# A change to a kernel

A Trainium2 kernel in raw Bass. Each change is traced through the code before it is run; then its result is given, and at the end why.

## The kernel

This version passes the check below. Parts that the changes do not touch are left out, as marked.

~~~python
def build(nc, a, out):
    import concourse.bass as bass
    from concourse import mybir
    from contextlib import ExitStack
    fp32, f32r, i32 = mybir.dt.float32, mybir.dt.float32r, mybir.dt.int32
    ALU, ACT, AX = mybir.AluOpType, mybir.ActivationFunctionType, mybir.AxisListType
    P = 128
    N, C = a["x"].shape
    E = a["src"].shape[0]
    NX = a["L0_ffn_Wr"].shape[1]
    KC = C // P
    TPC = 4
    CH = TPC * P
    NCH = -(-N // CH)
    ET = -(-E // P)
    GT = 4
    GE = GT * P
    NG = -(-E // GE)
    GB = -(-NG // P)
    GW = GB * P
    AW = N + P
# ... lines 22 to 24 left out
    def nodes(c):
        return min(CH, N - c * CH)
# ... lines 27 to 35 left out
    def sem(name):
        return top.enter_context(nc.semaphore(name))
    def sb(ctx, name, shape, dt=fp32):
        return ctx.enter_context(nc.sbuf_tensor(name, shape, dt))
    def ps(ctx, name, shape):
        return ctx.enter_context(nc.psum_tensor(name, shape, fp32))
    def rows(dram, c):
        for j, k, r in groups(c):
            lo = c * CH + j * P
            yield j, k, r, dram[lo:lo + k * r, :].rearrange("(k p) n -> p k n", p=r)
    def passes(x, w):
        return [(x[0], w[0]), (x[0], w[1]), (x[1], w[0])]
# ... lines 48 to 52 left out
    with top:
# ... lines 54 to 80 left out
        w1 = [sb(convs, f"w1_{i}", [P, KC, C]) for i in range(2)]
        w2 = [sb(convs, f"w2_{i}", [P, KC, C]) for i in range(2)]
        b1_all = [sb(convs, f"b1_{i}", [P, C]) for i in range(2)]
        agg = sb(convs, "agg", [P, KC, AW])
        z_stats = sb(convs, "z_stats", [P, KC, NCH, 6])
        edges = ExitStack()
        src_col = sb(edges, "src_col", [P, GT * GW], i32)
        rel_col = sb(edges, "rel_col", [P, GT * GW])
        ew_col = sb(edges, "ew_col", [P, GT * GW])
# ... lines 90 to 96 stand in the diff
                    v = agg[:, 0, i * GB * GE:(i + 1) * GB * GE]
                    return (v if dt == fp32 else v.bitcast(dt)).rearrange("p (b e) -> p b e", e=GE)
                assert 5 * GB * GE <= AW
                raw = {"src": in_agg(0, i32), "dst": in_agg(1, i32), "ew": in_agg(2)}
                src_f, dst_f = in_agg(3), in_agg(4)
                group_min = sb(s, "group_min", [P, GB])
                group_max = sb(s, "group_max", [P, GB])
                span = sb(s, "span", [P, 1])
# ... lines 105 to 112 stand in the diff
                H = [sb(s, f"a_h{i}", [P, TPC, C]) for i in range(3)]
                ST = [sb(s, f"a_st{i}", [P, TPC, 6]) for i in range(2)]
                pT = [ps(s, f"a_pt{i}", [P, KC * CH]) for i in range(2)]
                pH = [ps(s, f"a_ph{i}", [P, TPC, C]) for i in range(2)]
# ... lines 117 to 121 left out
                turned, evac, prod = sem("a_turned"), sem("a_evac"), sem("a_prod")
# ... lines 123 to 127 left out
                idx = sem("idx")
                base_p, turn_p, par_p = sem("base_p"), sem("turn_p"), sem("par_p")
                turn_a, par_v = sem("turn_a"), sem("par_v")
                base_st, base_ld = sem("base_st"), sem("base_ld")
                SRC, DST, MIN, MAX = 1, 2, 3, 4
# ... lines 133 to 146 stand in the diff
                full_blocks, last_groups, last_edges = NG // P, E // GE - (NG // P) * P, E % GE
                n_index = 1 + bool(last_groups) + bool(last_edges)
                with nc.Block() as block:
                    @block.sync
                    def _(g):
                        def load(c):
                            if c >= 3:
                                g.wait_ge(cent_a, c - 2)
                                g.wait_ge(cent_v, c - 2)
                            for j, k, r, d in rows(a["x"], c):
                                g.dma_start(X[c % 3][0:r, j:j + k, :], d).then_inc(x_in[c % 3], 16)
                        load(0)
                        load(1)
                        for i in range(NCH + 4):
                            c = i - 4
                            if 0 <= c < NCH:
                                g.wait_ge(rect, c + 1)
                                for j, k, r, d in rows(h_dram[0], c):
                                    g.dma_start(d, H[c % 3][0:r, j:j + k, :]).then_inc(h_out[c % 3], 16)
                            if i + 2 < NCH:
                                load(i + 2)
                        for c in range(NCH - 3, NCH):
                            g.wait_ge(h_out[c % 3], dma_value(c, 3))
                        g.nop()
                    @block.gpsimd
                    def _(g):
# ... lines 173 to 183 left out
                        for n, dram, landed in (("src", a["src"], src_in), ("dst", a["dst"], dst_in),
                                                ("ew", a["edge_weight"], ew_in)):
                            lo = full_blocks * P * GE
                            g.dma_start(raw[n][:, 0:full_blocks, :],
                                        dram[0:lo].rearrange("(b p e) -> p b e", p=P, e=GE)).then_inc(landed, 16)
                            if last_groups:
                                g.dma_start(raw[n][0:last_groups, GB - 1, :],
                                            dram[lo:lo + last_groups * GE].rearrange("(p e) -> p e", e=GE)).then_inc(landed, 16)
                            if last_edges:
                                lo += last_groups * GE
                                g.dma_start(raw[n][last_groups:last_groups + 1, GB - 1, 0:last_edges],
                                            dram[lo:E].rearrange("(p e) -> p e", p=1)).then_inc(landed, 16)
                                if n == "dst":
                                    need = GE - last_edges
                                    g.dma_start(raw[n][last_groups:last_groups + 1, GB - 1, last_edges:GE],
                                                dram[E - need:E].rearrange("(p e) -> p e", p=1)).then_inc(landed, 16)
# ... lines 200 to 205 left out
                        for layer in range(2):
                            for i, n in enumerate(("g", "b", "be", "m", "v")):
                                w = NX * KC
                                g.dma_start(prow[layer][w * i:w * (i + 1), :],
                                            a[f"L0_ffn_{n}{layer + 1}"].rearrange("e (m p) -> (e m) p", p=P)).then_inc(par_in, 16)
                        g.wait_ge(turn_a, NT)
# ... lines 212 to 215 left out
                    def _(g):
                        def weight(t, n, l, landed):
                            g.dma_start(t[:, :, :], a[f"L0_gnn_c{l + 1}_{n}"].rearrange("(k p) n -> p k n", p=P)).then_inc(landed, 16)
# ... lines 219 to 227 left out
                        for i in range(NCH + 4):
                            c = i - 2
                            if 0 <= c < NCH:
                                g.wait_ge(turned, c + 1)
                                if c >= 2:
                                    g.wait_ge(prod, c - 1)
                                nn = nodes(c)
                                g.activation(YT[c % 2][:, :, 0:nn],
                                             pT[c % 2][:, :].rearrange("p (k n) -> p k n", k=KC)[:, :, 0:nn],
                                             ACT.Copy).then_inc(evac, 1)
# ... lines 238 to 260 left out
                            if i == I_BASE:
# ... lines 262 to 264 left out
                                g.dma_start(base_row[:, :], base_dram.rearrange("(o b) p -> o (b p)", o=1)).then_inc(base_ld, 16)
                            if I_TURN <= i < I_TURN + NT:
                                what, bs = turns[i - I_TURN]
                                dstbuf = {"src": src_col, "ew": ew_col, "dst": rel_col}[what]
                                g.wait_ge(turn_p, i - I_TURN + 1)
# ... lines 270 to 275 left out
                    def _(g):
                        for n in ("src", "dst", "ew"):
                            g.memset(raw[n][:, GB - 1, :], 0).then_inc(clear, 1)
                        for i in range(NCH + 4):
                            c = i - 1
                            if 0 <= c < NCH:
                                if c >= 2:
                                    g.wait_ge(turned, c - 1)
                                if len(tiles(c)) == TPC:
                                    j, r = tiles(c)[TPC - 1]
                                    g.tensor_scalar(Y[c % 2][0:r, j, :], X[c % 3][0:r, j, :], mv_of(c)[0:r, j, 0:1], None,
                                                    ALU.subtract).then_inc(cent_v, 1)
# ... lines 288 to 293 left out
                            if 0 <= c < NCH:
                                g.wait_ge(prod, c + 1)
# ... lines 296 to 325 left out
                            if i == I_INDEX:
# ... lines 327 to 332 left out
                                g.tensor_reduce(group_min[:, :], dst_f[:, :, :], AX.X, ALU.min).then_inc(idx, 1)
                                g.tensor_reduce(group_max[:, :], dst_f[:, :, :], AX.X, ALU.max).then_inc(idx, 1)
                            if i == I_REL:
                                g.wait_ge(idx, MAX)
                                for e in range(GB):
                                    g.tensor_scalar(dst_f[:, e, :], dst_f[:, e, :], group_min[:, e:e + 1], None,
                                                    ALU.subtract).then_inc(idx, 1)
                                g.tensor_tensor(group_max[:, :], group_max[:, :], group_min[:, :], ALU.subtract).then_inc(idx, 1)
                                g.wait_ge(idx, REL + 1)
                                g.tensor_reduce(span[:, :], group_max[:, :], AX.X, ALU.max).then_inc(idx, 1)
                            if i == I_BASE:
# ... lines 344 to 346 left out
                                g.tensor_reduce(span[0:1, :], flat[0:1, 0:P], AX.X, ALU.max).then_inc(idx, 1)
                                g.wait_ge(idx, SPAN_ALL)
# ... lines 349 to 383 stand in the diff
                    def _(g):
                        g.wait_ge(init, 2)
                        for i in range(NCH + 4):
                            c = i - 2
                            if 0 <= c < NCH:
# ... lines 389 to 395 left out
                                if I_TURN <= c + 1 < I_TURN + NT:
                                    g.wait_ge(turn_a, c + 1 - I_TURN + 1)
# ... lines 398 to 405 left out
                            if 0 <= c < NCH:
# ... lines 407 to 417 left out
                                ins.then_inc(prod, 1)
# ... lines 419 to 432 left out
                            if I_TURN <= i < I_TURN + NT:
# ... lines 434 to 438 left out
                                for n, gb in enumerate(bs):
                                    for j in range(GT):
                                        ins = g.transpose(side[:, (n * GT + j) * P:(n * GT + j + 1) * P],
                                                          srcbuf[:, gb, j * P:(j + 1) * P], ident[:, :])
                                ins.then_inc(turn_p, 1)
                            if i == I_PAR:
                                g.wait_ge(evac, i - 2)
                                g.wait_ge(par_in, 16 * N_PAR)
# ... lines 447 to 471 stand in the diff
                far_idx = sb(s, f"{t}_idx", [P, 1], i32)
                rel_w = sb(s, f"{t}_rel", [P, GT * GW])
                rel_e, ew_e = sb(s, f"{t}_rel_e", [P, 1]), sb(s, f"{t}_ew_e", [P, 1])
                base_f = sb(s, f"{t}_base_f", [1, GW])
                base_w = sb(s, f"{t}_base_w", [1, GW], i32)
                def take(g, name):
                    g.wait_ge(far_sem[name], 1)
                    g.sem_clear(far_sem[name])
# ... lines 480 to 491 left out
                with nc.Block() as block:
                    @block.gpsimd
                    def _(g):
                        for e in range(ET):
                            col = e % GT * GW + e // GT
                            if e >= R:
                                g.wait_ge(g_mm, E0 + e - R + 1)
                            g.indirect_dma_start(G[e % R][:, :], None, h_dram[layer], bass.IndirectOffsetOnAxis(
                                ap=src_col[:, col:col + 1], axis=0)).then_inc(ga[e % R], 16)
                        g.wait_ge(g_mm, E0 + ET)
                        def tile(q, j):
                            g.tensor_copy(far_idx[:, :], src_col[:, bass.ds(q + j * GW, 1)]).then_inc(far_sem["idx"], 1)
                            take(g, "idx")
                            gathered = far_sem["gathered"]
                            g.indirect_dma_start(G[0][:, :], None, h_dram[layer], bass.IndirectOffsetOnAxis(
                                ap=far_idx[:, :], axis=0)).then_inc(gathered, 16)
                            g.wait_ge(gathered, 16)
                            g.dma_reset(range(gathered.num, gathered.num + 1))
                            g.sem_clear(gathered)
                            g.sem_inc(far_sem["landed"], 1)
                            take(g, "added")
                        turns(g, tile=tile)
# ... lines 514 to 544 stand in the diff
                            take(g, "onehot")
# ... lines 546 to 572 stand in the diff
                                g.wait_ge(g_mm, E0 + e - RO + 1)
# ... lines 574 to 616 stand in the diff
                        def start():
                            done(g.tensor_copy(rel_w[:, :], rel_col[:, :]))
                            done(g.tensor_copy(base_f[:, :], base_row[:, :]))
                        def window():
                            done(g.tensor_scalar(rel_w[:, :], rel_w[:, :], float(P), None, ALU.subtract))
                            done(g.tensor_scalar(base_f[:, :], base_f[:, :], float(P), float(N), ALU.add, ALU.min))
                            done(g.tensor_copy(base_w[:, :], base_f[:, :]))
                        def tile(q, j):
                            done(g.tensor_copy(rel_e[:, :], rel_w[:, bass.ds(q + j * GW, 1)]))
                            done(g.tensor_copy(ew_e[:, :], ew_col[:, bass.ds(q + j * GW, 1)]))
                            g.tensor_scalar(OH[0][:, :], lane[:, :], rel_e[:, :], ew_e[:, :], ALU.is_equal,
# ... lines 628 to 655 stand in the diff
            for m in range(KC):
                ins = g.bn_aggr(mv[:, m, :], stats[:, m, :, :].rearrange("p c s -> p (c s)"))
            ins.then_inc(bn_ag, 1)
            if b2 is not None:
                g.wait_ge(bn_ag, n + 1)
                g.tensor_tensor(mv[:, :, 0], mv[:, :, 0], b2, ALU.add).then_inc(bn_t, 1)
# ... lines 662 to 665 left out
            g.tensor_tensor(scale[:, :], mv[:, :, 1], conv_cols(layer, which), ALU.mult).then_inc(bn_t, 1)
            g.wait_ge(bn_t, at + 2)
            g.tensor_tensor(mv[:, :, 0], mv[:, :, 0], scale[:, :], ALU.mult).then_inc(bn_t, 1)
            g.wait_ge(bn_t, at + 3)
            g.tensor_tensor(shift[:, :], conv_cols(layer, which + 1), mv[:, :, 0], ALU.subtract).then_inc(bn_t, 1)
            at += 4
            if b2 is not None:
                g.wait_ge(bn_t, at)
                g.tensor_tensor(mv[:, :, 0], b2, scale[:, :], ALU.mult).then_inc(bn_t, 1)
                g.wait_ge(bn_t, at + 1)
                g.tensor_tensor(shift[:, :], shift[:, :], mv[:, :, 0], ALU.add).then_inc(bn_t, 1)
# ... lines 677 to 686 left out
        def tail_scalar(g, layer, sc1, sh1, mv, after_pair=None):
            norm_scalar(g, 2 * layer, mv[0])
            g.wait_ge(bn_t, bn_after[2 * layer])
# ... lines 690 to 694 left out
        def tail_vector(g, layer, stats, sc1, sh1, mv):
            norm_vector(g, 2 * layer, layer, 1, mv[0], z_stats, sc1, sh1, conv_cols(layer, 0))
            for n, (c0, chunks, lo, hi) in enumerate(PAIRS):
                for m in range(KC):
                    g.wait_ge(c_u, KC * (NP * layer + n) + m + 1)
# ... lines 700 to 702 left out
            g.wait_ge(c_us, KC * NP * (layer + 1))
            norm_vector(g, 2 * layer + 1, layer, 3, mv[1], stats, sc2, sh2)
        def second_layer():
            with ExitStack() as s:
                w1h, w1l = (sb(s, f"b_w1_{n}", [P, KC, C], f32r) for n in ("hi", "lo"))
# ... lines 708 to 711 left out
                V = [sb(s, f"b_v{i}", [P, KC, CH]) for i in range(2)]
                VH = [sb(s, f"b_vh{i}", [P, KC, CH], f32r) for i in range(3)]
                VL = [sb(s, f"b_vl{i}", [P, KC, CH], f32r) for i in range(3)]
# ... lines 715 to 720 stand in the diff
                    def _(g):
                        for c in range(NCH):
                            g.wait_ge(b_rect, c + 1)
                            for j, k, r, d in rows(h_dram[1], c):
                                g.dma_start(d, H[c % 3][0:r, j:j + k, :]).then_inc(h_out[c % 3], 16)
                        for c in range(NCH - 3, NCH):
                            g.wait_ge(h_out[c % 3], dma_value(c, 3))
                        g.nop()
                    @block.gpsimd
                    def _(g):
                        for c in range(NCH):
                            lo = c * CH
                            g.wait_ge(b_v, c + 1)
# ... lines 734 to 740 stand in the diff
                            c = i
                            if c < NCH:
                                nn, lo = nodes(c), c * CH
                                if c >= 2:
                                    g.wait_ge(b_vl, c - 1)
                                for m in range(KC):
                                    ins = g.activation(V[c % 2][:, m, 0:nn], agg[:, m, lo:lo + nn], ACT.Relu,
                                                       bias=sh2[:, m:m + 1], scale=sc2[:, m:m + 1])
                                ins.then_inc(b_v, 1)
                            c = i - 3
                            if 0 <= c < NCH:
                                g.wait_ge(b_bias, c + 1)
                                for j, k, r in groups(c):
                                    v = H[c % 3][0:r, j:j + k, :]
                                    ins = g.activation(v, v, ACT.Relu)
# ... lines 756 to 763 stand in the diff
                            if 0 <= c < NCH:
                                nn = nodes(c)
                                g.wait_ge(b_v, c + 1)
                                if c >= 3:
                                    g.wait_ge(b_prod, c - 2)
                                g.tensor_copy(VH[c % 3][:, :, 0:nn], V[c % 2][:, :, 0:nn]).then_inc(b_vh, 1)
                                g.wait_ge(b_vh, c + 1)
                                g.tensor_tensor(VL[c % 3][:, :, 0:nn], V[c % 2][:, :, 0:nn],
                                                VH[c % 3][:, :, 0:nn].bitcast(fp32), ALU.subtract).then_inc(b_vl, 1)
                            c = i - 3
                            if 0 <= c < NCH:
                                g.wait_ge(b_prod, c + 1)
                                if c >= 3:
                                    g.wait_ge(h_out[c % 3], dma_value(c - 3, 3))
                                for j, k, r in groups(c):
                                    ins = g.tensor_tensor(
                                        H[c % 3][0:r, j:j + k, :], pH[c % 2][0:r, j:j + k, :],
                                        b1_all[1][0:r, :].unsqueeze(1).broadcast_to([r, k, C]), ALU.add)
# ... lines 782 to 788 stand in the diff
                                g.wait_ge(b_bias, c - 1)
                            pairs = passes((VH[c % 3], VL[c % 3]), (w1h, w1l))
                            for j, r in tiles(c):
                                for n, (x, w) in enumerate(pairs):
                                    for k in range(KC):
                                        ins = g.matmul(pH[c % 2][0:r, j, :], x[:, k, j * P:j * P + r], w[:, k, :],
                                                       start=n == 0 and k == 0, stop=n == 2 and k == KC - 1)
                            ins.then_inc(b_prod, 1)
        def last_norms():
            with ExitStack() as s:
# ... lines 799 to 802 left out
                with nc.Block() as block:
                    @block.sync
                    def _(g):
                        for n, (c0, chunks, lo, hi) in enumerate(PAIRS):
                            g.wait_ge(c_u, KC * (NP + n + 1))
                            for c in chunks:
                                g.dma_start(u_cols(c), agg[:, :, c * CH:c * CH + nodes(c)]).then_inc(u_st[c > 0], 16)
                                if c == 0:
                                    for j, k, r, d in rows(a["x"], 0):
                                        g.dma_start(xr[0:r, j:j + k, :], d).then_inc(f_xin, 16)
                                    g.wait_ge(u_st[0], 16)
                                    g.dma_start(u[:, :, 0:nodes(0)], u_cols(0)).then_inc(f_uin, 16)
                                    for i in range(WB):
                                        g.dma_start(wst[i][:, :, :], ffn_weight(i)).then_inc(f_wld[i], 16)
                        g.wait_ge(u_st[1], 16 * (NCH - 1))
                        g.nop()
                    @block.scalar
                    def _(g):
                        tail_scalar(g, 1, sc1, sh1, mv)
                    @block.vector
                    def _(g):
                        tail_vector(g, 1, stats, sc1, sh1, mv)
                        for i in range(WB):
                            g.wait_ge(f_wld[i], 16)
                        g.wait_ge(f_xin, 16 * len(groups(0)))
                        g.wait_ge(f_uin, 16)
                        g.memset(ones_row[0:1, 0:1], 1.0)
        def experts():
            with ExitStack() as s:
# ... lines 832 to 874 left out
                f_hi, f_full, f_lo = ([sem(f"f_{n}{i}") for i in range(2)] for n in ("hi", "full", "lo"))
                f_acc = sem("f_acc")
                f_out = [sem(f"f_out{i}") for i in range(2)]
                def prep(i, step):
                    c, e = divmod(i, NX)
                    if step in ("logits", "gate", "bias_turn", "bias", "residual"):
                        first = {"logits": 0, "gate": 1, "bias_turn": None, "bias": 2, "residual": None}[step]
# ... lines 882 to 891 left out
                with nc.Block() as block:
                    @block.sync
                    def _(g):
# ... lines 895 to 923 left out
                    def _(g):
                        g.memset(gT[:, :].bitcast(fp32), 0.0).then_inc(f_clr, 1)
                        g.memset(bo3[:, :].bitcast(fp32), 0.0).then_inc(f_clr, 1)
                    @block.scalar
                    def _(g):
# ... lines 929 to 940 left out
                        def residual(c):
                            nn = nodes(c)
# ... lines 943 to 953 left out
                        def turn(c):
                            nn = nodes(c)
# ... lines 956 to 979 left out
                        def hidden(l, p, q):
                            c, e = divmod(q, NX)
                            nn = nodes(c)
# ... lines 983 to 1030 left out
                    def _(g):
# ... lines 1032 to 1092 left out
                        def turn(c):
                            nn = nodes(c)
# ... lines 1095 to 1126 left out
                        def bias_turn(c):
                            nn = nodes(c)
# ... lines 1129 to 1137 left out
                        def hidden(l, q):
                            nn = nodes(q // NX)
# ... lines 1140 to 1188 left out
                    def _(g):
# ... lines 1190 to 1204 left out
                        def logits(c):
                            nn = nodes(c)
# ... lines 1207 to 1231 left out
                        def wide(o, w, xh, xl, e, nn, done):
# ... lines 1233 to 1237 left out
                            ins.then_inc(done, 1)
                        prep_rows(0)
                        turn(0)
                        for i in range(NS + 2):
# ... lines 1242 to 1279 left out
                            if i >= 2:
# ... lines 1281 to 1288 left out
                                for j, r in tiles(c):
                                    for n, (x, w) in enumerate(((hhi[1][b], whi["Wo"]), (hhi[1][b], wlo["Wo"]), (hlo[1][b], whi["Wo"]))):
                                        for k in range(KC):
                                            ins = g.matmul(p3[0:r, j, :], x[:, k, j * P:j * P + r], w[:, e, k, :],
                                                           start=n == 0 and k == 0, stop=n == 2 and k == KC - 1)
# ... lines 1294 to 1301 stand in the diff
        experts()
def kernel(**inputs):
# ... lines 1304 to 1317 left out
~~~

## The check

Each version is built for the chip and then run in the instruction-level simulator with its race detector on. The run must end, and the outputs must be finite and agree with the reference within bounds. A version can fail by a data race, a semaphore race, a deadlock, NaN or inf, wrong values, a read of memory that it has not written, or a refusal by the build. The simulator fills memory that was never written with NaN and refuses most reads of bytes that still belong to an earlier tile. The race detector takes semaphore waits and drains, with what follows from them, as order. Queue order serves between TensorE's matmuls and transposes, except in the row-tile case below; on another engine it does not order a compute instruction's write after an earlier compute instruction's read, whatever the distance. It also counts as data races, when nothing orders them, two engines on one PSUM bank and 32-partition quadrant, reads included; two matmuls from different row tiles of one tiling mode into one bank and quadrant; and two Pool instructions in which different Q7 cores both read or both write the same 16 partitions, the cores being counted from each operand's start partition. A wait on an engine's compute instruction covers its earlier compute instructions. Most reads of SBUF or PSUM bytes last written under another tensor's name are refused, padding included.

## Change 1, to the kernel above

~~~diff
--- before.py
+++ after.py
@@ -90,7 +90,6 @@
         base_row = sb(edges, "base_row", [1, GW], i32)
         lane = sb(edges, "lane", [P, P])
         far = sb(edges, "far", [1, 1], i32)
-        whole_row = sb(edges, "whole_row", [1, GW], i32)
         def first_layer():
             with ExitStack() as s:
                 def in_agg(i, dt=fp32):
@@ -105,8 +104,6 @@
                 base_i = sb(s, "base_i", [GB, P], i32)
                 prow = [sb(s, f"prow{i}", [P, P]) for i in range(3)]
                 brow = sb(s, "brow", [1, 2 * C])
-                base_f, rise = sb(s, "base_f", [1, GW]), sb(s, "rise", [1, GW])
-                ordered, narrow = sb(s, "ordered", [1, 1]), sb(s, "narrow", [1, 1])
                 X = [sb(s, f"a_x{i}", [P, TPC, C]) for i in range(3)]
                 Y = [sb(s, f"a_y{i}", [P, TPC, C]) for i in range(2)]
                 YT = [sb(s, f"a_yt{i}", [P, KC, CH]) for i in range(2)]
@@ -133,14 +130,12 @@
                 REL = MAX + GB
                 SPAN = REL + 2
                 BASE_I, SPAN_ALL, FAR = SPAN + 1, SPAN + 2, SPAN + 4
-                WHOLE = FAR + 11
                 per = (KC * CH) // GE
                 turns = [(what, list(range(lo, min(lo + per, GB))))
                          for lo in range(0, GB, per) for what in ("src", "ew", "dst")]
                 NT = len(turns)
                 I_INDEX, I_REL, I_BASE, I_TURN = 5, 6, 7, 8
-                I_WHOLE = I_TURN + NT
-                I_PAR = I_WHOLE + 2
+                I_PAR = I_TURN + NT
                 assert I_PAR < NCH
                 def mv_of(c):
                     return ln1[:, c * TPC:(c + 1) * TPC, :]
@@ -349,35 +344,12 @@
                                 g.tensor_copy(far[:, :], span[0:1, :]).then_inc(idx, 1)
                                 g.wait_ge(idx, SPAN_ALL + 1)
                                 g.tensor_single_scalar(far[:, :], far[:, :], P.bit_length() - 1, ALU.arith_shift_right).then_inc(idx, 1)
-                            if i == I_WHOLE:
-                                n = FAR
-                                g.wait_ge(base_ld, 16)
-                                g.tensor_copy(base_f[:, 0:NG], base_row[:, 0:NG]).then_inc(idx, 1)
-                                g.wait_ge(idx, n + 1)
-                                g.tensor_tensor(rise[:, 0:NG - 1], base_f[:, 1:NG], base_f[:, 0:NG - 1], ALU.subtract).then_inc(idx, 1)
-                                g.wait_ge(idx, n + 2)
-                                g.tensor_reduce(ordered[:, :], rise[:, 0:NG - 1], AX.X, ALU.min).then_inc(idx, 1)
-                                g.wait_ge(idx, n + 3)
-                                g.tensor_single_scalar(ordered[:, :], ordered[:, :], 0.0, ALU.is_ge).then_inc(idx, 1)
-                                g.tensor_copy(narrow[:, :], far[:, :]).then_inc(idx, 1)
-                                g.wait_ge(idx, n + 5)
-                                g.tensor_single_scalar(narrow[:, :], narrow[:, :], 0.0, ALU.is_equal).then_inc(idx, 1)
-                                g.wait_ge(idx, n + 6)
-                                g.tensor_tensor(narrow[:, :], narrow[:, :], ordered[:, :], ALU.mult).then_inc(idx, 1)
-                                g.tensor_single_scalar(whole_row[:, 0:NG], base_row[:, 0:NG], CH.bit_length() - 1,
-                                                       ALU.arith_shift_right).then_inc(idx, 1)
-                                g.wait_ge(idx, n + 8)
-                                g.tensor_copy(base_f[:, 0:NG], whole_row[:, 0:NG]).then_inc(idx, 1)
-                                g.wait_ge(idx, n + 9)
-                                g.tensor_scalar(base_f[:, 0:NG], base_f[:, 0:NG], float(NCH - 2), narrow[:, :],
-                                                ALU.min, ALU.mult).then_inc(idx, 1)
-                                g.wait_ge(idx, n + 10)
-                                g.tensor_copy(whole_row[:, 0:NG], base_f[:, 0:NG]).then_inc(idx, 1)
                             if i == I_PAR:
                                 g.wait_ge(par_p, 1)
                                 for k, (dst, w) in enumerate(((ffn_p[0], 5 * NX * KC), (ffn_p[1], 5 * NX * KC), (conv_p, 10 * KC))):
                                     ins = g.tensor_copy(dst[:, :], pT[(i - 1) % 2][:, k * P:k * P + w])
                                 ins.then_inc(par_v, 1)
+                        g.wait_ge(base_ld, 16)
                         g.wait_ge(w_in, 48)
                         g.memset(base_i[0:1, 0:1], 0)
                     @block.tensor
@@ -447,25 +419,19 @@
                                 for k, w in enumerate((5 * NX * KC, 5 * NX * KC, 10 * KC)):
                                     ins = g.transpose(side[:, k * P:k * P + w], prow[k][0:w, :], ident[0:w, 0:w])
                                 ins.then_inc(par_p, 1)
-        R, RO, AHEAD = 10, 10, 4
+        R, RO, AHEAD = 24, 24, 16
         ga = [sem(f"g_ga{i}") for i in range(R)]
-        g_oh, g_mm, g_hi, g_lo, g_z = sem("g_oh"), sem("g_mm"), sem("g_hi"), sem("g_lo"), sem("g_z")
-        g_add, g_st, w_hi, w_lo = sem("g_add"), sem("g_st"), sem("w_hi"), sem("w_lo")
-        far_sem = {n: sem(f"far_{n}")
-                   for n in ("idx", "gathered", "landed", "onehot", "sums", "cut", "prod", "added", "fixed")}
+        g_oh, g_mm, g_add = sem("g_oh"), sem("g_mm"), sem("g_add")
+        far_sem = {n: sem(f"far_{n}") for n in ("idx", "gathered", "landed", "onehot", "sums", "added", "fixed")}
         def gathered_value(layer, e):
             return 16 * (layer * len(range(e % R, ET, R)) + e // R + 1)
         def aggregate(layer):
             with ExitStack() as s:
-                w2h, w2l = (sb(s, f"g{layer}_w2_{n}", [P, KC, C], f32r) for n in ("hi", "lo"))
                 G = [sb(s, f"g{layer}_{i}", [P, C]) for i in range(R)]
                 OH = [sb(s, f"oh{layer}_{i}", [P, P]) for i in range(RO)]
-                SH = [sb(s, f"sh{layer}_{i}", [P, KC, P], f32r) for i in range(2)]
-                SL = [sb(s, f"sl{layer}_{i}", [P, KC, P], f32r) for i in range(2)]
-                pS = [ps(s, f"ps{layer}_{i}", [P, KC, CH]) for i in range(2)]
-                pZ = [ps(s, f"pz{layer}_{i}", [P, CH]) for i in range(2)]
+                PB = 4
+                pS = [ps(s, f"ps{layer}_{i}", [P, KC, CH]) for i in range(PB)]
                 E0, Q0 = layer * ET, layer * NG
-                n_split = 2 * layer + 1
                 BATCH = 16
                 sums_of = [min((q + 1) * GT, ET) for q in range(NG)]
                 t = f"x{layer}"
@@ -514,31 +480,16 @@
                         g.nop()
                     @block.tensor
                     def _(g):
-                        for q in range(NG + 1):
-                            for j in range(GT):
-                                e = q * GT + j
-                                if e < ET:
-                                    g.wait_ge(ga[e % R], gathered_value(layer, e))
-                                    g.wait_ge(g_oh, E0 + e + 1)
-                                    if j == 0 and q >= 2:
-                                        g.wait_ge(g_lo, Q0 + q - 1)
-                                    for k in range(KC):
-                                        ins = g.matmul(pS[q % 2][:, k, 0:P], G[e % R][:, k * P:(k + 1) * P], OH[e % RO][:, :],
-                                                       start=j == 0, stop=j == GT - 1 or e == ET - 1)
-                                    ins.then_inc(g_mm, 1)
-                                p = q - 1
-                                if j == 2 and p >= 0:
-                                    if p == 0:
-                                        g.wait_ge(w_lo, n_split)
-                                    g.wait_ge(g_lo, Q0 + p + 1)
-                                    if p >= 2:
-                                        g.wait_ge(g_add, Q0 + p - 1)
-                                    for m in range(KC):
-                                        for n, (x, w) in enumerate(passes((SH[p % 2], SL[p % 2]), (w2h, w2l))):
-                                            for k in range(KC):
-                                                ins = g.matmul(pZ[p % 2][:, m * P:(m + 1) * P], w[:, k, m * P:(m + 1) * P],
-                                                               x[:, k, :], start=n == 0 and k == 0, stop=n == 2 and k == KC - 1)
-                                    ins.then_inc(g_z, 1)
+                        for e in range(ET):
+                            q, j = divmod(e, GT)
+                            g.wait_ge(ga[e % R], gathered_value(layer, e))
+                            g.wait_ge(g_oh, E0 + e + 1)
+                            if j == 0 and q >= PB:
+                                g.wait_ge(g_add, Q0 + q - PB + 1)
+                            for k in range(KC):
+                                ins = g.matmul(pS[q % PB][:, k, 0:P], G[e % R][:, k * P:(k + 1) * P], OH[e % RO][:, :],
+                                               start=j == 0, stop=j == GT - 1 or e == ET - 1)
+                            ins.then_inc(g_mm, 1)
                         g.wait_ge(g_add, Q0 + NG)
                         def tile(q, j):
                             take(g, "landed")
@@ -546,27 +497,10 @@
                             for k in range(KC):
                                 ins = g.matmul(pS[0][:, k, 0:P], G[0][:, k * P:(k + 1) * P], OH[0][:, :], start=True, stop=True)
                             ins.then_inc(far_sem["sums"], 1)
-                            take(g, "cut")
-                            for m in range(KC):
-                                for n, (x, w) in enumerate(passes((SH[0], SL[0]), (w2h, w2l))):
-                                    for k in range(KC):
-                                        ins = g.matmul(pZ[0][:, m * P:(m + 1) * P], w[:, k, m * P:(m + 1) * P], x[:, k, :],
-                                                       start=n == 0 and k == 0, stop=n == 2 and k == KC - 1)
-                            ins.then_inc(far_sem["prod"], 1)
                         turns(g, tile=tile)
                         g.nop()
-                    @block.scalar
-                    def _(g):
-                        g.activation(w2h[:, :, :], w2[layer][:, :, :], ACT.Copy).then_inc(w_hi, 1)
-                        for p in range(NG):
-                            g.wait_ge(g_mm, E0 + sums_of[p])
-                            if p >= 2:
-                                g.wait_ge(g_z, Q0 + p - 1)
-                            g.activation(SH[p % 2][:, :, :], pS[p % 2][:, :, 0:P], ACT.Copy).then_inc(g_hi, 1)
                     @block.vector
                     def _(g):
-                        g.wait_ge(w_hi, n_split)
-                        g.tensor_tensor(w2l[:, :, :], w2[layer][:, :, :], w2h[:, :, :].bitcast(fp32), ALU.subtract).then_inc(w_lo, 1)
                         def onehot(e):
                             col = e % GT * GW + e // GT
                             if e >= RO:
@@ -574,43 +508,20 @@
                             g.tensor_scalar(OH[e % RO][:, :], lane[:, :], rel_col[:, col:col + 1], ew_col[:, col:col + 1],
                                             ALU.is_equal, ALU.mult).then_inc(g_oh, 1)
                         regs = [g.alloc_register(f"g{layer}_base{i}") for i in range(BATCH)]
-                        chunk = g.alloc_register(f"g{layer}_chunk")
-                        whole = g.alloc_register(f"g{layer}_whole")
-                        g.reg_mov(chunk, 0)
-                        def chunk_stats(c, m):
-                            return g.bn_stats(z_stats[:, m, bass.ds(c, 1), :].rearrange("p c s -> p (c s)"),
-                                              agg[:, m, bass.ds(c * CH, CH)])
-                        built = 0
-                        for q in range(NG + 1):
-                            p = q - 1
-                            for j in range(GT):
-                                e = q * GT + j
-                                while e < ET and built < min(e + 1 + AHEAD, ET):
-                                    onehot(built)
-                                    built += 1
-                                if j == 0 and p >= 0:
-                                    g.wait_ge(g_hi, Q0 + p + 1)
-                                    g.tensor_tensor(SL[p % 2][:, :, :], pS[p % 2][:, :, 0:P], SH[p % 2][:, :, :].bitcast(fp32),
-                                                    ALU.subtract).then_inc(g_lo, 1)
-                                if j == 3 and p >= 0:
-                                    if p % BATCH == 0:
-                                        k = min(BATCH, NG - p)
-                                        g.load(regs[0:k], base_row[0:1, p:p + k])
-                                    base = g.snap(regs[p % BATCH], min_val=0, max_val=N - 1)
-                                    win = agg[:, :, bass.ds(base, P)]
-                                    g.wait_ge(g_z, Q0 + p + 1)
-                                    if p >= 1:
-                                        g.wait_ge(g_add, Q0 + p)
-                                    g.tensor_tensor(win, win, pZ[p % 2][:, 0:KC * P].rearrange("p (k n) -> p k n", k=KC),
-                                                    ALU.add).then_inc(g_add, 1)
-                                    if p % 4 == 3 and p + 1 < NG:
-                                        now = g.snap(chunk, min_val=0, max_val=NCH - 2)
-                                        g.wait_ge(g_add, Q0 + p + 1)
-                                        for m in range(KC):
-                                            chunk_stats(now, m)
-                                        g.load([whole], whole_row[0:1, p + 1:p + 2])
-                                        g.reg_add(chunk, chunk, 1)
-                                        g.reg_alu(chunk, chunk, whole, ALU.min)
+                        for e in range(AHEAD):
+                            onehot(e)
+                        for q in range(NG):
+                            for e in range(q * GT + AHEAD, min((q + 1) * GT + AHEAD, ET)):
+                                onehot(e)
+                            if q % BATCH == 0:
+                                k = min(BATCH, NG - q)
+                                g.load(regs[0:k], base_row[0:1, q:q + k])
+                            base = g.snap(regs[q % BATCH], min_val=0, max_val=N - 1)
+                            win = agg[:, :, bass.ds(base, P)]
+                            g.wait_ge(g_mm, E0 + sums_of[q])
+                            if q >= 1:
+                                g.wait_ge(g_add, Q0 + q)
+                            g.tensor_tensor(win, win, pS[q % PB][:, :, 0:P], ALU.add).then_inc(g_add, 1)
                         def done(ins):
                             ins.then_inc(far_sem["fixed"], 1)
                             take(g, "fixed")
@@ -628,28 +539,72 @@
                                             ALU.mult).then_inc(far_sem["onehot"], 1)
                             base = g.value_load(base_w[0:1, bass.ds(q, 1)], min_val=0, max_val=N)
                             take(g, "sums")
-                            done(g.tensor_copy(SH[0][:, :, :], pS[0][:, :, 0:P]))
-                            g.tensor_tensor(SL[0][:, :, :], pS[0][:, :, 0:P], SH[0][:, :, :].bitcast(fp32),
-                                            ALU.subtract).then_inc(far_sem["cut"], 1)
-                            take(g, "prod")
                             win = agg[:, :, bass.ds(base, P)]
-                            done(g.tensor_tensor(win, win, pZ[0][:, 0:KC * P].rearrange("p (k n) -> p k n", k=KC), ALU.add))
+                            done(g.tensor_tensor(win, win, pS[0][:, :, 0:P], ALU.add))
                             g.sem_inc(far_sem["added"], 1)
                         g.wait_ge(g_add, Q0 + NG)
                         g.wait_ge(g_mm, E0 + ET)
-                        g.wait_ge(g_z, Q0 + NG)
                         turns(g, start, window, tile)
                         g.nop()
-                        first = g.snap(chunk, min_val=0, max_val=NCH - 2)
-                        left = g.alloc_register(f"g{layer}_left")
-                        g.reg_mov(left, NCH - 1)
-                        g.reg_alu(left, left, chunk, ALU.subtract)
-                        with g.Fori(0, left) as c:
-                            now = g.snap(first + c, min_val=0, max_val=NCH - 2)
+        w2_hi, w2_lo = sem("w2_hi"), sem("w2_lo")
+        z_hi, z_lo, z_mm, z_back, z_st = sem("z_hi"), sem("z_lo"), sem("z_mm"), sem("z_back"), sem("z_st")
+        def product(layer):
+            with ExitStack() as s:
+                w2h, w2l = (sb(s, f"z{layer}_w2_{n}", [P, KC, C], f32r) for n in ("hi", "lo"))
+                AH = [sb(s, f"z{layer}_ah{i}", [P, KC, CH], f32r) for i in range(3)]
+                AL = [sb(s, f"z{layer}_al{i}", [P, KC, CH], f32r) for i in range(3)]
+                pZ = [ps(s, f"pz{layer}_{i}", [P, KC, CH]) for i in range(4)]
+                C0 = layer * NCH
+                with nc.Block() as block:
+                    @block.scalar
+                    def _(g):
+                        g.activation(w2h[:, :, :], w2[layer][:, :, :], ACT.Copy).then_inc(w2_hi, 1)
+                        for i in range(NCH + 2):
+                            if i < NCH:
+                                c, nn = i, nodes(i)
+                                if c >= 3:
+                                    g.wait_ge(z_mm, C0 + c - 2)
+                                g.activation(AH[c % 3][:, :, 0:nn], agg[:, :, c * CH:c * CH + nn], ACT.Copy).then_inc(z_hi, 1)
+                            if i >= 2:
+                                c, nn = i - 2, nodes(i - 2)
+                                g.wait_ge(z_mm, C0 + c + 1)
+                                g.activation(agg[:, :, c * CH:c * CH + nn], pZ[c % 4][:, :, 0:nn], ACT.Copy).then_inc(z_back, 1)
+                    @block.vector
+                    def _(g):
+                        g.wait_ge(w2_hi, layer + 1)
+                        g.tensor_tensor(w2l[:, :, :], w2[layer][:, :, :], w2h[:, :, :].bitcast(fp32),
+                                        ALU.subtract).then_inc(w2_lo, 1)
+                        for i in range(NCH + 2):
+                            if i < NCH:
+                                c, nn = i, nodes(i)
+                                g.wait_ge(z_hi, C0 + c + 1)
+                                if c >= 3:
+                                    g.wait_ge(z_mm, C0 + c - 2)
+                                g.tensor_tensor(AL[c % 3][:, :, 0:nn], agg[:, :, c * CH:c * CH + nn],
+                                                AH[c % 3][:, :, 0:nn].bitcast(fp32), ALU.subtract).then_inc(z_lo, 1)
+                            if i >= 2:
+                                c, nn = i - 2, nodes(i - 2)
+                                g.wait_ge(z_mm, C0 + c + 1)
+                                for m in range(KC):
+                                    ins = g.bn_stats(z_stats[:, m, c, :], pZ[c % 4][:, m, 0:nn])
+                                ins.then_inc(z_st, 1)
+                        g.wait_ge(z_st, C0 + NCH)
+                        g.wait_ge(z_back, C0 + NCH)
+                    @block.tensor
+                    def _(g):
+                        g.wait_ge(w2_lo, layer + 1)
+                        for c in range(NCH):
+                            nn = nodes(c)
+                            g.wait_ge(z_lo, C0 + c + 1)
+                            if c >= 4:
+                                g.wait_ge(z_back, C0 + c - 3)
+                                g.wait_ge(z_st, C0 + c - 3)
                             for m in range(KC):
-                                chunk_stats(now, m)
-                        for m in range(KC):
-                            g.bn_stats(z_stats[:, m, NCH - 1, :], agg[:, m, (NCH - 1) * CH:N])
+                                for n, (x, w) in enumerate(passes((AH[c % 3], AL[c % 3]), (w2h, w2l))):
+                                    for k in range(KC):
+                                        ins = g.matmul(pZ[c % 4][:, m, 0:nn], w[:, k, m * P:(m + 1) * P], x[:, k, 0:nn],
+                                                       start=n == 0 and k == 0, stop=n == 2 and k == KC - 1)
+                            ins.then_inc(z_mm, 1)
         bn_ag, bn_sd, bn_t = sem("bn_ag"), sem("bn_sd"), sem("bn_t")
         def norm_vector(g, n, layer, which, mv, stats, scale, shift, b2=None):
             at = bn_before[n]
@@ -715,6 +670,7 @@
                 H = [xr] + [sb(s, f"b_h{i}", [P, TPC, C]) for i in range(2)]
                 b_v, b_vh, b_vl, b_prod = sem("b_v"), sem("b_vh"), sem("b_vl"), sem("b_prod")
                 b_bias, b_rect = sem("b_bias"), sem("b_rect")
+                b_w1h, b_w1l = sem("b_w1h"), sem("b_w1l")
                 h_out = [sem(f"b_h_out{i}") for i in range(3)]
                 with nc.Block() as block:
                     @block.sync
@@ -734,7 +690,7 @@
                             g.memset(agg[:, :, lo:(lo + nodes(c) if c < NCH - 1 else AW)], 0.0)
                     @block.scalar
                     def _(g):
-                        g.activation(w1h[:, :, :], w1[1][:, :, :], ACT.Copy).then_inc(w_hi, 1)
+                        g.activation(w1h[:, :, :], w1[1][:, :, :], ACT.Copy).then_inc(b_w1h, 1)
                         tail_scalar(g, 0, sc1, sh1, mv)
                         g.wait_ge(bn_t, bn_after[1])
                         for i in range(NCH + 4):
@@ -756,8 +712,8 @@
                                 ins.then_inc(b_rect, 1)
                     @block.vector
                     def _(g):
-                        g.wait_ge(w_hi, 2)
-                        g.tensor_tensor(w1l[:, :, :], w1[1][:, :, :], w1h[:, :, :].bitcast(fp32), ALU.subtract).then_inc(w_lo, 1)
+                        g.wait_ge(b_w1h, 1)
+                        g.tensor_tensor(w1l[:, :, :], w1[1][:, :, :], w1h[:, :, :].bitcast(fp32), ALU.subtract).then_inc(b_w1l, 1)
                         tail_vector(g, 0, stats, sc1, sh1, mv)
                         for i in range(NCH + 4):
                             c = i - 1
@@ -782,7 +738,7 @@
                                 ins.then_inc(b_bias, 1)
                     @block.tensor
                     def _(g):
-                        g.wait_ge(w_lo, 2)
+                        g.wait_ge(b_w1l, 1)
                         for c in range(NCH):
                             g.wait_ge(b_vl, c + 1)
                             if c >= 2:
@@ -1294,8 +1250,10 @@
                                 ins.then_inc(f_m[2], 1)
         first_layer()
         aggregate(0)
+        product(0)
         second_layer()
         aggregate(1)
+        product(1)
         edges.close()
         last_norms()
         convs.close()
~~~

### Trace

1. The diff, hunk by hunk.
 - `whole_row`, `base_f`, `rise`, `ordered` and `narrow` go from SBUF.
 - `WHOLE` and `I_WHOLE` go; `I_PAR` becomes `I_TURN + NT`, two iterations earlier.
 - Vector loses the `I_WHOLE` chain; its `wait_ge(base_ld, 16)` moves to the tail of the block.
 - `R, RO, AHEAD` become 24, 24, 16. Semaphores `g_hi`, `g_lo`, `g_z`, `g_st`, `w_hi`, `w_lo` and far `cut`, `prod` go.
 - `aggregate` loses `w2h/w2l`, `SH`, `SL`, `pZ`; `pS` grows to `PB = 4` buffers.
 - Tensor in `aggregate` does only the sums, ScalarE nothing, Vector adds `pS` straight into `agg`; the register-driven chunk statistics go.
 - New `product(layer)`: `w2h/w2l`, `AH`, `AL`, four `pZ`, semaphores `w2_hi, w2_lo, z_hi, z_lo, z_mm, z_back, z_st`.
 - `second_layer` gets its own `b_w1h`, `b_w1l`; `product(0)` and `product(1)` are called after each aggregate.

2. Moved `base_ld` wait. `base_row` is filled by a scalar-queue DMA that increments `base_ld`. Its next reader is `g.load(regs[0:k], base_row...)` in `aggregate`, a later Block, and Vector still waits for 16 before leaving this one. The tail `g.memset(base_i[0:1, 0:1], 0)` follows that wait, and the load of `base_row` follows the store that consumed `base_i`. Ordered.

3. `I_PAR` two iterations earlier: does the parameter transpose land in a pT still in use? At i, Vector's copy of the parameters reads `pT[(i - 1) % 2]`. With i = I_PAR the earlier chunk in that slot is i-3, and `g.wait_ge(evac, i - 2)` covers it. The turn of iteration I_PAR-2 used the same parity; the tensor loop at I_PAR-1 has c+1 = I_PAR-2 and waits `turn_a`. The last turn, at I_PAR-1, uses the other parity. The wait on `par_v` before the slot's reuse is in left-out lines, so no finding rests on it.

4. `aggregate` one-hots and gathers. Vector builds 0..15 first, no wait since 16 < 24. At q = 0 it builds 16..19; at q = 1, 20..23; at q = 2, 24..27, with `g_mm >= E0 + e - 23`, so at most E0+4, which is group 0 finished. At general q the largest e is 4q+19, needing E0+4q-4 matmuls, all of groups up to q-2. Those need one-hots already built and adds up to group q-6. No cycle. The last q stops at ET. Gather e waits the matmul of e-24, so `G` and `ga[e % 24]` are reused in order.

5. `aggregate` PSUM. The first layer holds two `[P, KC * CH]` and two `[P, TPC, C]` tensors, each KC banks of 2 KiB, so 4·KC banks fit in 8 and KC is at most 2. Four `pS` also take 4·KC banks, and so do four `pZ`. At q = 4 Tensor waits `g_add >= Q0 + 1`, the add of group 0, before starting in slot 0. Vector waits `g_mm >= E0 + sums_of[q]` before reading slot q % 4. At q = 1 it waits `g_add >= Q0 + 1` before touching overlapping windows in `agg`. Each k has its own bank, so `start` does not clear a neighbour's bits. Closed.

6. Far path. Vector takes `sums`, adds `pS[0]` and waits through `done` before `sem_inc(added)`; gpsimd takes `added` before the next gather, and Tensor takes `landed` after that. The removed `cut`/`prod` pair leaves no unordered reuse of `pS[0]`, `G[0]` or `OH[0]`.

7. SBUF growth with KC = 2, C = 256: `G` 24 KiB and `OH` 12 KiB, against 10+5+4+4 before, so 13 KiB more. `second_layer` holds at least V 8, VH 12, VL 12, w1 4 and H 8 KiB under the same outer tensors. A whole total cannot be formed, since N is not shown. `product` takes 4+24 KiB.

8. `product`, operands and first trip. ScalarE writes `AH[0]` from `agg`, incrementing `z_hi`; Vector waits `z_hi >= C0+1`, writes `AL[0]`, incrementing `z_lo`; Tensor waits `z_lo >= C0+1` and multiplies into `pZ[0]`, incrementing `z_mm`. `w2h` reaches Tensor through `w2_hi` then `w2_lo`. Reuse of `AH`/`AL` at c = 3 waits `z_mm >= C0+1`. The writeback to `agg` for chunk c waits `z_mm`, which follows `z_lo`, so Vector's read of that chunk is past. All legal and ordered.

9. `product`, the readers of `pZ`. At i = 2, ScalarE runs `g.wait_ge(z_mm, C0 + c + 1)` with c = 0, then `g.activation(agg[...], pZ[c % 4][:, :, 0:nn], ACT.Copy)`. It reads both banks of `pZ[0]`, all four quadrants. Vector at i = 2 runs the same `g.wait_ge(z_mm, C0 + c + 1)`, then `g.bn_stats(z_stats[:, m, c, :], pZ[c % 4][:, m, 0:nn])` for m = 0 and 1. That is the same banks and quadrants. Does another semaphore order the two?

10. From ScalarE to Vector: Vector waits only `w2_hi`, `z_hi` and `z_mm` inside the loop. At i = 2 it has waited `z_hi >= C0+3`, raised by `AH[2]`, which ScalarE issues before its `pZ[0]` copy. The next `z_hi`, C0+4, comes after the copy, but Vector waits for it only at i = 3, after its `bn_stats`. `z_back` is awaited by Vector only after the loop.

11. From Vector to ScalarE: ScalarE waits only `z_mm`. For chunk 0 the value C0+1 needs Vector's `AL[0]`, issued before the `bn_stats` of chunk 0. ScalarE never waits `z_st`. The sole waiters on `z_st` during the loop are Tensor's, at c >= 4. At i = 3 the picture is the same for `pZ[1]`; a middle trip i = 10 has c = 8, slot 0, with `z_mm >= C0+9` on both engines; the last trip has c = NCH-1, likewise.

12. So the two reads of one PSUM bank and quadrant are unordered in every trip. The Trainium skill states on its PSUM page that ScalarE-read with VectorE-read on one bank × quadrant collides, reads included, and the check counts it too.

13. Remaining places. Tensor's reuse at c = 4 waits both `z_back >= C0+1` and `z_st >= C0+1`, so Tensor against either reader is ordered. `second_layer`: `b_w1h` and `b_w1l` reach 1 and are waited at 1. Algebra: sums times W2 after accumulation equals the sum of products, so the values would hold.

14. Weighing: steps 2 to 8 and 13 give no earlier fault in printed lines. The unordered ScalarE copy and Vector `bn_stats` on `pZ[c % 4]` arise on any schedule, from chunk 0 of `product(0)`. The forecast is a data race, in the form of a PSUM bank conflict between two readers.

Verdict before the run: it fails with a data race (chance of passing: 4 in 100).

### Result

The version failed with a data race.

~~~text
PsumBankConflict: PSUM bank conflict (core 0): Activation READ(pz0_0) and the earlier DVE READ(pz0_0) both use PSUM bank 0, partitions 0-31, and nothing orders them: the earlier instruction is DVE instruction #2352 and engine Activation is only synchronized with DVE instructions through #2349.
Prior Instruction I-21724 : DVE BNStats wait:S[z_mm]>=1 out=[dt.float32@z_stats_set:[[300, 128], [1, 6]]] in=[dt.float32@pz0_0_set:[[1024, 128], [1, 512]]] 
Current Instruction I-21620 : ACT Activation wait:S[z_mm]>=1 out=[dt.float32@agg_set:[[25256, 128], [12628, 2], [1, 512]]] in=[dt.float32@pz0_0_set:[[1024, 128], [1, 1024]], 0, 1, 0] func=ActivationFunctionType.Copy  update:S[z_back]++1
~~~

## Trying a fix

Steps 9 to 12 found this: the message has ScalarE's copy of `pz0_0` synchronized only through DVE #2349, likely `AL[0]`, while the bank 0 `bn_stats` is #2352. ScalarE needs the matching `z_st` count before reading `pZ[c % 4]`; one wait inside the loop covers every chunk.

~~~diff
--- before.py
+++ after.py
@@ -569,4 +569,5 @@
                                 c, nn = i - 2, nodes(i - 2)
                                 g.wait_ge(z_mm, C0 + c + 1)
+                                g.wait_ge(z_st, C0 + c + 1)
                                 g.activation(agg[:, :, c * CH:c * CH + nn], pZ[c % 4][:, :, 0:nn], ACT.Copy).then_inc(z_back, 1)
                     @block.vector
~~~

`z_st` rises once per chunk, on the last `bn_stats`, so C0 + c + 1 puts both bank reads before the copy, in both layers. No cycle forms: at trip i Vector needs `z_hi` for chunk i, which ScalarE raises before the new wait, and `z_mm` for chunk i - 2. Tensor's waits for slot reuse name chunk c - 4 only. What remains is a fault hidden behind this stop, in `product(1)` or the second layer, or a value error. Chance of passing: 88 in 100.

The patched version passed the check.

The run confirms that the one wait is enough for the simulator; the patched version was not run on a chip. It cures the fault with no surplus order, since two readers of one bank need one. It gives up the overlap of a chunk's copy with its statistics, and makes Tensor's `z_st` wait redundant. Vector could instead wait for `z_back` before its `bn_stats`. Taking #2349 as `AL[0]` fits the printed order.

## Why change 1 failed

The deciding rule, in the message and on the Trainium skill's PSUM page alike, is that two engines on one bank and quadrant need an order, reads included. Before the change ScalarE and Vector both read `pS`, but Vector waited `g_hi` first, and `pZ` had Vector as its sole reader.

A chip would be harmed if the reads overlap, as the shared wait invites: that page measures ScalarE-read with VectorE-read raising `PSUM_COLLISION`, with mostly wrong data.

The trace in hindsight. Steps 9 to 12 decided it, and they hold, apart from a slip without effect in step 10: Vector's `w2_hi` wait stands before its loop, not inside it.

Recounted and correct: the 13 KiB of growth in step 7, the one-hot bound 4q+19 in step 4, and 4·KC banks in step 5. The message's 1024-element row confirms KC = 2.

Step 3 left the `par_v` reuse open, and its turn parities rest on left-out lines; so does step 2's remark that the `base_row` load follows the store from `base_i`. The patched version keeps those parts and passes in the simulator, and it also fits the SBUF total left open in step 7.

To carry over. When a change gives one matmul result in PSUM two consumers on ScalarE and VectorE, check that a semaphore orders the two reads against each other. A shared wait on the matmul does not order them, and reads by two engines on one bank and quadrant collide if they overlap in time, even at different addresses.
